# A change to a kernel

A Trainium2 kernel in raw Bass. Each change is traced through the code before it is run; then its result is given, and at the end why.

## The inputs

From the reference program:

~~~python
kernel_name = 'mk_dlrm_tower_d1_rec_r8_5430c8'
~~~

The reference program's inputs, by name, type and shape:

~~~text
dense_ctx: float32 [512, 16]
ids: int32 [512, 39]
tbl_0: float32 [1250, 16]
tbl_1: float32 [1250, 16]
tbl_2: float32 [1000, 16]
tbl_3: float32 [12500, 16]
tbl_4: float32 [125000, 16]
tbl_5: float32 [1250, 16]
tbl_6: float32 [1000, 16]
tbl_7: float32 [12500, 16]
tbl_8: float32 [12500, 16]
tbl_9: float32 [125000, 16]
tbl_10: float32 [125000, 16]
tbl_11: float32 [125000, 16]
tbl_12: float32 [12500, 16]
tbl_13: float32 [125000, 16]
tbl_14: float32 [1250, 16]
tbl_15: float32 [1250, 16]
tbl_16: float32 [1000, 16]
tbl_17: float32 [125000, 16]
tbl_18: float32 [1000, 16]
tbl_19: float32 [1250, 16]
tbl_20: float32 [12500, 16]
tbl_21: float32 [125000, 16]
tbl_22: float32 [1000, 16]
tbl_23: float32 [125000, 16]
tbl_24: float32 [1000, 16]
tbl_25: float32 [12500, 16]
tbl_26: float32 [1000, 16]
tbl_27: float32 [1000, 16]
tbl_28: float32 [12500, 16]
tbl_29: float32 [1250, 16]
tbl_30: float32 [1250, 16]
tbl_31: float32 [125000, 16]
tbl_32: float32 [1000, 16]
tbl_33: float32 [1000, 16]
tbl_34: float32 [1250, 16]
tbl_35: float32 [1250, 16]
tbl_36: float32 [1000, 16]
tbl_37: float32 [1250, 16]
tbl_38: float32 [1250, 16]
W_top1: float32 [400, 512]
b_top1: float32 [512]
W_top2: float32 [512, 256]
b_top2: float32 [256]
W_top3: float32 [256, 1]
L0_rec_W0: float32 [128, 1521]
L0_rec_b0: float32 [128]
L0_rec_W1: float32 [128, 4992]
L0_rec_b1: float32 [128]
L0_rec_W2: float32 [128, 4992]
L0_rec_b2: float32 [128]
~~~

## The kernel

This version passes the check below. Parts that the changes do not touch are left out, as marked.

~~~python
import concourse.bass as bass
from concourse import mybir
from contextlib import ExitStack
import numpy as np
F32 = mybir.dt.float32
F32R = mybir.dt.float32r
I32 = mybir.dt.int32
ALU = mybir.AluOpType
ACT = mybir.ActivationFunctionType
AX = mybir.AxisListType
VOCAB = [1250, 1250, 1000, 12500, 125000, 1250, 1000, 12500, 12500, 125000, 125000, 125000, 12500,
         125000, 1250, 1250, 1000, 125000, 1000, 1250, 12500, 125000, 1000, 125000, 1000, 12500, 1000,
         1000, 12500, 1250, 1250, 125000, 1000, 1000, 1250, 1250, 1000, 1250, 1250]
B, NF, D, H = 512, 39, 16, 128
CTX = 16
T1, T2 = 512, 256
P = 128
TB = P // D
TG = 4
GB = TB * TG
NG = B // GB
NJ = 40
PG = 2
# ... lines 24 to 38 stand in the diff
D_SLOTS, V_SLOTS, G_SLOTS = ([k for k in range(NBK) if KIND[k] == x] for x in "DVG")
assert len(V_SLOTS) == 3 and len(G_SLOTS) == 3 and LAST4 in G_SLOTS[0:2]
N_ACT = len(V_SLOTS) + len(G_SLOTS)
STEPS = [(5, 5), (6, 6), (7, 7), (9, 9), ('V', 9), ('G', 9), ('A', 9), ('F', 9), ('H', 9)]
DONE, n = {}, 0
for what, _ in STEPS:
# ... lines 45 to 96 stand in the diff
            return es.enter_context(nc.sbuf_tensor(name, shape, dt))
        def pb(name):
            return es.enter_context(nc.psum_tensor(name, [P, 512], F32))
        def sem(name):
# ... lines 101 to 114 stand in the diff
        sv = [scaled[:, i, :] for i in range(3)]
        sg = [scaled[:, 3 + i, :] for i in range(3)]
        gsum = [scaled[:, 6 + i, :] for i in range(2)]
        acc = sb("acc", [P, 512])
        acc_b = sb("acc_b", [P, 512])
        x2 = sb("x2", [P, 2, H])
        rows = [sb("rows", [P, QF, D]), sb("rows_second", [P, QF, D])]
# ... lines 122 to 128 stand in the diff
        first_sb = sb("first_sb", [P, QF], I32)
        idx = sb("idx", [P, 2, QF], I32)
        ident = sb("ident", [P, P])
        bmask = sb("bmask", [P, TB])
# ... lines 133 to 163 stand in the diff
        s_gadd = sem("s_gadd")
        s_chain = sem("s_chain")
        s_outer = sem("s_outer")
        s_outer_sb = sem("s_outer_sb")
        s_w2 = sem("s_w2")
# ... lines 169 to 175 left out
        s_h1ps = sem("s_h1ps")
        s_h1 = sem("s_h1")
        s_h2ps = sem("s_h2ps")
        s_h2 = sem("s_h2")
        s_yps = sem("s_yps")
# ... lines 181 to 238 stand in the diff
        @block.sync
        def _(sp):
            sp.dma_start(ids_sb[:, :], ids).then_inc(s_ids, 16)
            sp.dma_start(first_sb[:, :], first_row).then_inc(s_ids, 16)
            sp.dma_start(ident[:, :], ident_in).then_inc(s_const, 16)
            sp.dma_start(bmask[:, :], bmask_in).then_inc(s_const, 16)
            sp.dma_start(bias[:, 0:1], b0).then_inc(s_const, 16)
            sp.dma_start(bias[:, 1:2], b2).then_inc(s_const, 16)
            sp.dma_start(bias[:, 4:8], bt1).then_inc(s_const, 16)
            sp.dma_start(bias[:, 8:10], bt2).then_inc(s_const, 16)
            sp.dma_start(bias[:, 10:12], wt3).then_inc(s_const, 16)
            sp.dma_start(sg[G_SLOTS.index(LAST4)][:, 3 * H:4 * H], b1.broadcast_to((P, H))).then_inc(s_const, 16)
# ... lines 251 to 258 stand in the diff
            sp.dma_start(wt2_sb, wt2).then_inc(s_top, 16)
            sp.dma_start(ctx_sb[:, :], ctx_t).then_inc(s_top, 16)
            sp.wait_ge(s_ysb, 1)
            sp.dma_start(out, acc[0:1, 0:B]).then_inc(s_out, 16)
# ... lines 263 to 280 stand in the diff
                if k < 4:
                    for i in range(4):
# ... lines 283 to 292 stand in the diff
                        last = nc.tensor.transpose(
                            ps[:, t * 2 * HALF1:t * 2 * HALF1 + HALF1 + QF],
# ... lines 295 to 321 stand in the diff
                pe.wait_ge(s_chain, count(g, TG * CHAIN, (t + 1) * CHAIN))
                pe.wait_ge(s_embd, n + 1)
                if not (isinstance(n, int) and n == 0):
                    pe.wait_ge(s_outer_sb, n)
                nc.tensor.matmul(ps_g[:, 0:TB * NJ], x2[:, t % 2, :],
                                 embd[:, :, :].rearrange("p b j -> p (b j)"),
                                 start=True, stop=True).then_inc(s_outer, 1)
# ... lines 329 to 349 stand in the diff
                        pe.wait_ge(s_x1, count(g, 2, 1))
                    if not (first and s < YB):
                        tb, kb = divmod((s - YB) % NS, NBK)
                        gb = g if s >= YB else g - 1
                        if KIND[kb] == "D":
                            pe.wait_ge(s_chain, count(gb, TG * CHAIN, tb * CHAIN + DONE[kb]))
                        else:
                            n = sum(KIND[i] != "D" for i in range(kb + 1))
                            pe.wait_ge(s_scaled, count(gb, TG * N_ACT, tb * N_ACT + n))
                    f, m = fields_of(k)
                    o = y[s % YB][:, 0:m * H]
                    if first and t == 0:
                        pe.wait_ge(s_w1lo, k + 1)
                    hi = x1_hi[:, par, t * P:(t + 1) * P]
                    lo = x1_lo[:, par, t * P:(t + 1) * P]
                    nc.tensor.matmul(o, hi, w_hi[:, f * H:(f + m) * H], start=True, stop=False)
# ... lines 366 to 382 stand in the diff
                body(pair * 2 + 2, 0)
            body(NG - 1, 1, last=True)
            def h1_early(m):
                c = slice(m * P, (m + 1) * P)
                nc.tensor.matmul(h1_ps[m][:, :], wt1_sb[:, 0, c], x_sum0, start=True, stop=False)
# ... lines 388 to 399 stand in the diff
            for m in range(4):
                nc.tensor.matmul(h1_ps[m][:, :], wt1_sb[:, 1, m * P:(m + 1) * P], outer[:, NF, :],
                                 start=False, stop=False)
            def fields3(j, half, start=False, stop=False):
                pe.wait_ge(s_w2lo, j + 3)
# ... lines 405 to 421 left out
            for m in range(2):
                for c in range(4):
                    pe.wait_ge(s_h1, c + 1)
                    last = nc.tensor.matmul(h2_ps[m][:, :], wt2_sb[:, c, m * P:(m + 1) * P], scaled[:, c, :],
                                            start=(c == 0), stop=(c == 3))
                last.then_inc(s_h2ps, 1)
            for c in range(2):
                pe.wait_ge(s_h2, c + 1)
                last = nc.tensor.matmul(ps_g[0:1, :], bias[:, 10 + c:11 + c], scaled[:, 6 + c, :],
                                        start=(c == 0), stop=(c == 1))
# ... lines 432 to 461 stand in the diff
                if y_before is not None:
# ... lines 463 to 470 stand in the diff
                nc.scalar.copy(outer[:, :, bass.ds(n * TB, TB)],
                               ps_g[:, 0:TB * NJ].rearrange("p (b j) -> p j b", b=TB)).then_inc(s_outer_sb, 1)
# ... lines 473 to 492 stand in the diff
                        outer_out(g if t else g - 1, (t - 1) % TG)
# ... lines 494 to 500 stand in the diff
                    if KIND[k] == "V":
                        v = V_SLOTS.index(k)
                        dst = sv[v]
                        if not fresh:
                            after = DONE[D_SLOTS[0]] if v == 0 else DONE["V"]
                            act.wait_ge(s_chain, count(g, TG * CHAIN, (t - 1) * CHAIN + after))
                    else:
                        v = G_SLOTS.index(k)
                        dst = sg[v]
                        if not fresh:
                            act.wait_ge(s_gadd, count(g, TG * 2, (t - 1) * 2 + (1 if v < 2 else 2)))
                    for i in range(m):
                        last_i = nc.scalar.mul(dst[:, i * H:(i + 1) * H], y[s % YB][:, i * H:(i + 1) * H],
                                               embs[:, par, t, f + i:f + i + 1])
# ... lines 515 to 533 stand in the diff
                body(pair * 2 + 1, 1)
                body(pair * 2 + 2, 0)
            act.wait_ge(s_x1, 2 * NG)
            nc.scalar.activation(x_sum0, z0[:, :], ACT.Identity, bias=b0x, scale=1.0).then_inc(s_z, 1)
            body(NG - 1, 1, last=True)
            outer_out(NG - 1, TG - 1)
            def high3(j, half, free=None):
# ... lines 541 to 543 left out
                nc.scalar.copy(w2_hi_flat[:, c], w2_raw[:, bass.ds(j * H, 3 * H)]).then_inc(s_w2hi, 1)
                for i in range(3):
                    nc.scalar.copy(o_hi[3 * half + i],
                                   outer_flat[:, bass.ds((j + i) * B, B)]).then_inc(s_ohi, 1)
            act.wait_ge(s_w2, 16)
            act.wait_ge(s_l0, NCH * NG)
            act.wait_ge(s_outer_sb, NG * TG)
            act.wait_ge(s_y, NS * NG)
# ... lines 552 to 557 left out
            act.wait_ge(s_l2, NF)
            nc.scalar.activation(x_sum2, ps_x1[:, :], ACT.Identity, bias=b2x, scale=1.0).then_inc(s_z, 1)
            for m in range(4):
                act.wait_ge(s_h1ps, m + 1)
                nc.scalar.activation(scaled[:, m, :], h1_ps[m][:, :], ACT.Relu, bias=bias[:, 4 + m:5 + m],
                                     scale=1.0).then_inc(s_h1, 1)
            for m in range(2):
                act.wait_ge(s_h2ps, m + 1)
                nc.scalar.activation(scaled[:, 6 + m, :], h2_ps[m][:, :], ACT.Relu, bias=bias[:, 8 + m:9 + m],
# ... lines 567 to 589 stand in the diff
                                               in1=x1_hi[:, par, :].bitcast(F32), op0=ALU.add,
                                               op1=ALU.subtract).then_inc(s_x1, 1)
                nc.vector.reduce_sum(z0[:, bass.ds(g1 * GB, GB)],
                                     ps_x1[:, :].rearrange("p (b d) -> p b d", d=D),
                                     axis=AX.X).then_inc(s_x1, 1)
            def body(g, par, first=False, last=False):
                for s in range(NS):
                    t, k = divmod(s, NBK)
                    base = t * CHAIN
                    def chained(n):
# ... lines 600 to 612 stand in the diff
                            bank = y[(t * NBK + step) % YB]
                            dve.wait_ge(s_y, count(g, NS, t * NBK + step + 1))
                            start = step == D_SLOTS[0]
                            if start:
                                a = sum(KIND[i] != "D" for i in range(V_SLOTS[0] + 1))
                                dve.wait_ge(s_scaled, count(g, TG * N_ACT, t * N_ACT + a))
                            for i in range(m):
# ... lines 620 to 624 left out
                                nc.vector.scalar_tensor_tensor(
                                    out=acc[:, b], in0=bank[:, b], scalar=embs[:, par, t, f + i:f + i + 1],
                                    in1=sv[0][:, b] if start else acc[:, b],
                                    op0=ALU.mult, op1=ALU.add).then_inc(s_chain, 1)
                        elif step == "V":
                            a = sum(KIND[i] != "D" for i in range(V_SLOTS[2] + 1))
                            dve.wait_ge(s_scaled, count(g, TG * N_ACT, t * N_ACT + a))
                            chained(0)
                            nc.vector.tensor_tensor(acc_b[:, :], sv[1], sv[2], ALU.add).then_inc(s_chain, 1)
                        elif step == "G":
                            dve.wait_ge(s_gadd, count(g, TG * 2, t * 2 + 2))
                            chained(DONE["V"])
                            nc.vector.tensor_tensor(acc_b[:, :], acc_b[:, :], gsum[1],
                                                    ALU.add).then_inc(s_chain, 1)
                        elif step == "A":
                            chained(DONE["G"])
                            nc.vector.tensor_tensor(acc[:, :], acc[:, :], acc_b[:, :],
                                                    ALU.add).then_inc(s_chain, 1)
                        elif step == "F":
                            chained(DONE["A"])
                            nc.vector.tensor_tensor(acc_b[:, 0:256], acc[:, 0:256], acc[:, 256:512],
                                                    ALU.add).then_inc(s_chain, 1)
                        else:
                            chained(DONE["F"])
                            tile_before = count(g, TG, t - 1)
                            if not (isinstance(tile_before, int) and tile_before <= 0):
# ... lines 651 to 661 stand in the diff
                nc.vector.tensor_tensor(w_lo[:, c], w1_raw[:, c], w_hi[:, c].bitcast(F32),
# ... lines 663 to 685 stand in the diff
                body(pair * 2 + 2, 0)
            body(NG - 1, 1, last=True)
            def low3(j, half):
                for i in range(3):
                    dve.wait_ge(s_ohi, j + (i + 1))
                    nc.vector.tensor_tensor(o_lo[3 * half + i], outer_flat[:, bass.ds((j + i) * B, B)],
                                            o_hi[3 * half + i].bitcast(F32), ALU.subtract).then_inc(s_olo, 1)
# ... lines 693 to 697 left out
        def _(pool):
            def row_numbers(at, buffer):
                pool.sem_inc(s_pool_passed)
                nc.gpsimd.tensor_tensor(idx[:, buffer, :], ids_sb[:, bass.ds(at, QF)], first_sb[:, :],
                                        ALU.add).then_inc(s_idx, 2)
            def gather(buffer, i):
# ... lines 704 to 706 left out
                ).then_inc(s_rows[buffer], 16)
            def block_diagonal(g, par, t):
# ... lines 709 to 711 left out
                nc.gpsimd.tensor_tensor(embd[:, :, :],
                                        embs[:, par, t, :].unsqueeze(1).broadcast_to((P, TB, NJ)),
                                        bmask[:, :].unsqueeze(2).broadcast_to((P, TB, NJ)),
                                        ALU.mult).then_inc(s_embd, 1)
            def add(g, t, which, first):
                slot = G_SLOTS[which + 1]
                a = sum(KIND[i] != "D" for i in range(slot + 1))
                pool.wait_ge(s_scaled, count(g, TG * N_ACT, t * N_ACT + a))
                if which == 0:
                    if not (first and t == 0):
                        pool.wait_ge(s_gadd, count(g, TG * 2, t * 2))
                    nc.gpsimd.tensor_tensor(gsum[0], sg[0], sg[1], ALU.add).then_inc(s_gadd, 1)
                else:
                    pool.wait_ge(s_gadd, count(g, TG * 2, t * 2 + 1))
                    if not (first and t == 0):
# ... lines 727 to 733 stand in the diff
                        block_diagonal(g, par, i)
                    elif what == "add":
                        add(g, i // 2, i % 2, first)
                    elif last:
                        continue
# ... lines 739 to 763 stand in the diff
                body(pair * 2 + 1, 1)
                body(pair * 2 + 2, 0)
            body(NG - 1, 1, last=True)
            pool.wait_ge(s_rows[0], 16 * QF * (NIDX // PG - 1) - 16 * (QF - N_EVEN))
            def weights3(j, half, threes):
                c = slice(3 * half * H, 3 * (half + 1) * H)
                pool.wait_ge(s_w2hi, threes)
                pool.sem_inc(s_pool_passed)
                nc.gpsimd.tensor_tensor(w2_lo_flat[:, c], w2_raw[:, bass.ds(j * H, 3 * H)],
                                        w2_hi_flat[:, c].bitcast(F32), ALU.subtract).then_inc(s_w2lo, 3)
# ... lines 774 to 777 left out
def _layout(inputs):
# ... lines 779 to 782 left out
    ids = ids.reshape(NIDX // PG, GB2, 2, QF).transpose(2, 1, 0, 3).reshape(P, NIDX // PG * QF)
    first = np.zeros(NJ, np.int32)
    first[0:NF] = np.cumsum([0] + VOCAB[:-1])
    first_row = np.repeat(first.reshape(2, 1, QF), GB2, axis=1).reshape(P, QF)
# ... lines 787 to 802 stand in the diff
        return w.reshape(H, NF, H).transpose(2, 1, 0).reshape(H, NF * H)
    return [
        ("table", table), ("ids_g", ids), ("first_row", first_row), ("ident_c", ident), ("bmask_c", bmask),
        ("w0a", chunks(w0a, NCH).reshape(P, NCH * H)), ("w0b", chunks(w0b, NCH).reshape(P, NCH * H)),
# ... lines 807 to 814 left out
def kernel(**inputs):
    import concourse.bacc as bacc
    from concourse.bass_utils import run_bass_kernel_spmd
    nc = bacc.Bacc("TRN2", target_bir_lowering=False, num_devices=1)
    arrays, args = {}, []
    for name, a in _layout(inputs):
        a = np.ascontiguousarray(a)
# ... lines 822 to 827 stand in the diff
~~~

## The check

Each version is built for the chip and then run in the instruction-level simulator with its race detector on. The run must end, and the outputs must be finite and agree with the reference within bounds. A version can fail by a data race, a semaphore race, a deadlock, NaN or inf, wrong values, a read of memory that it has not written, or a refusal by the build. The simulator fills memory that was never written with NaN and refuses most reads of bytes that still belong to an earlier tile. The race detector takes semaphore waits and drains, with what follows from them, as order. Queue order serves between TensorE's matmuls and transposes, except in the row-tile case below; on another engine it does not order a compute instruction's write after an earlier compute instruction's read, whatever the distance. It also counts as data races, when nothing orders them, two engines on one PSUM bank and 32-partition quadrant, reads included; two matmuls from different row tiles of one tiling mode into one bank and quadrant; and two Pool instructions in which different Q7 cores both read or both write the same 16 partitions, the cores being counted from each operand's start partition. A wait on an engine's compute instruction covers its earlier compute instructions. Most reads of SBUF or PSUM bytes last written under another tensor's name are refused, padding included.

## Change 1, to the kernel above

~~~diff
--- before.py
+++ after.py
@@ -24,15 +24,15 @@
 GB2 = PG * GB
 QF = NJ // 2
 HALF1 = 32
+NSH = 3
 NCH = 7
-FBLOCKS = [(0, 7), (7, 7), (14, 7), (21, 6), (27, 6), (33, 6)]
-BLOCK_PAIRS = [m * (NF - a) for a, m in FBLOCKS]
-BLOCK_ENDS = [sum(BLOCK_PAIRS[:i + 1]) for i in range(len(FBLOCKS))]
-NPAIR = BLOCK_ENDS[-1]
-assert (NCH - 1) * P < NPAIR <= NCH * P
+PP = NF * NSH
+XROWS = 2 * NF - 20
+XBASE = [17 - NSH * c for c in range(NCH - 1)] + [0]
+SHIFTS = [[19 - base - r for r in range(NSH)] for base in XBASE]
 NBK = 10
 NS = TG * NBK
-YB = 4
+YB = 5
 KIND = "GGVVGDDDVD"
 FIELDS4 = [2, 9, 3, 1, 0, 4, 5, 6, 7, 8]
 LAST4 = FIELDS4.index(9)
@@ -45,52 +45,32 @@
     n += 4 if what in D_SLOTS else 1
     DONE[what] = n
 CHAIN = n
-T_AT = {0: 4, 1: 8, 2: 10, 3: 17, 4: 20, 5: 28, 6: 28}
-M_AT = {0: 8, 1: 15, 2: 18, 3: 22, 4: 27, 5: 33, 6: 33}
-E_AT = {0: 0, 1: 2, 2: 5, 3: 9, 4: 16}
-PE_AT = {(what, i): slot for what, at in (("T", T_AT), ("E", E_AT), ("M", M_AT)) for i, slot in at.items()}
-COPY_AT = 5
-E4_ODD = 0
+E_AT = {4: 7, 0: 10, 1: 12, 2: 15, 3: 18}
+M_AT = {0: 9, 1: 13, 2: 16, 3: 20, 4: 24, 5: 28, 6: 32}
 ACT_LEAD = 1
-DVE_LAG = 1
-X1_ACT, X1_DVE = 33, 35
-N_EVEN = 10
-POOL_BOTH = {("diagonal", t): t * NBK + [8.1, 8.1, 8.1, 8.1][t] for t in range(TG)}
-POOL_BOTH |= {("add", 2 * t + w): t * NBK + [5.5, 7.5][w] for t in range(TG) for w in range(2)}
-GATHER_EVEN = [11, 12, 12, 13, 16, 20, 20, 26, 33, 35]
-GATHER_ODD = [2, 5, 5, 6, 8, 21, 21, 23, 23, 24]
-PAIRS_EVEN, PAIRS_ODD = [22.9, 26, 30, 30], [10, 15, 28, 36.9]
-POOL_AT = [POOL_BOTH | {("gather", i): GATHER_EVEN[i] for i in range(N_EVEN)}
-           | {("pairs", t): PAIRS_EVEN[t] for t in range(TG)},
-           POOL_BOTH | {("gather", N_EVEN + i): GATHER_ODD[i] for i in range(QF - N_EVEN)}
-           | {("pairs", t): PAIRS_ODD[t] for t in range(TG)}]
-def extras(shift=0, kinds="TEM"):
-    at = {}
-    for (what, i), s in sorted(PE_AT.items(), key=lambda x: x[1]):
-        if what in kinds:
-            at.setdefault(max(0, s + shift), []).append((what, i))
-    return at
-def with_extras(shift, kinds):
-    even = extras(shift, kinds)
-    odd = {s: [e for e in es if e[0] != "E"] for s, es in even.items()}
-    if "E" in kinds:
-        odd.setdefault(max(0, E4_ODD + shift), []).insert(0, ("E", 4))
-    return [even, odd]
-PE_EXTRA, ACT_EXTRA, DVE_EXTRA = with_extras(0, "TEM"), with_extras(-ACT_LEAD, "TE"), with_extras(DVE_LAG, "T")
+X1_ACT, X1_DVE = 34, 36
 G_SLOT = 7
 G_ACT = 7
-UNITS = [[e for s in range(NS) for e in extra.get(s, []) if e[0] in "TE"] for extra in PE_EXTRA]
-NU = [len(units) for units in UNITS]
-assert NU[0] % 2 == 0 and NU[1] % 2 == 0
-PRO = [("E", k, 0) for k in range(5)] + [("T", 0, 0), ("T", 1, 0), ("E", 4, 1)]
-PRO += [("T", c, 0) for c in range(2, NCH)]
-PRO_UNITS = [(what, i) for what, i, _ in PRO]
-NPU = len(PRO_UNITS)
+POOL_BOTH = {("diagonal", t): t * NBK + 8.1 for t in range(TG)}
+POOL_BOTH |= {("add", 2 * t + w): t * NBK + [5.5, 7.5][w] for t in range(TG) for w in range(2)}
+POOL_BOTH |= {("product", c): M_AT[c] - 5.1 for c in range(NCH)}
+N_EVEN = 10
+GATHER_EVEN = [19, 20, 22, 23, 26, 30, 31, 34, 37, 39]
+GATHER_ODD = [0, 2, 3, 5, 9, 13, 16, 20, 22, 26]
+POOL_AT = [POOL_BOTH | {("gather", i): GATHER_EVEN[i] for i in range(N_EVEN)},
+           POOL_BOTH | {("gather", N_EVEN + i): GATHER_ODD[i] for i in range(QF - N_EVEN)}]
+EVEN_E = [4, 0, 1, 2, 3]
+ODD_E = [4]
 NIDX = NG + 2 * PG
+def units(par):
+    return EVEN_E if par == 0 else ODD_E
+def pe_extra(s, par):
+    es = [("E", i) for i in units(par) if E_AT[i] == s]
+    return es + [("M", c) for c in range(NCH) if M_AT[c] == s]
 def count(g, per_group, within):
     return g * per_group + within
 def build(nc, table, ids, first_row, ident_in, bmask_in, w0a, w0b, w1, w2, b0, b1, b2,
-          wt1, wt1c, bt1, wt2, bt2, wt3, ctx_t, out):
+          wt1, wt1c, bt1, wt2, bt2, wt3, ctx_t, xt, out):
     es = ExitStack()
     with es:
         def sb(name, shape, dt=F32):
@@ -101,14 +81,12 @@
             return es.enter_context(nc.semaphore(name))
         w_hi = sb("w_hi", [P, NF * H], F32R)
         w_lo = sb("w_lo", [P, NF * H], F32R)
-        w0_hi = sb("w0_hi", [P, NCH, H], F32R)
-        w0_lo = sb("w0_lo", [P, NCH, H], F32R)
+        w0s = sb("w0s", [P, NCH, H])
         outer = sb("outer", [P, NJ, B])
         outer_flat = outer[:, :, :].rearrange("p j b -> p (j b)")
-        pairs = sb("pairs", [P, 2, TG, NPAIR])
-        pairs_flat = pairs[:, :, :, :].rearrange("p a t n -> p (a t n)")
-        pt_hi = sb("pt_hi", [P, 2, 512], F32R)
-        pt_lo = sb("pt_lo", [P, 2, 512], F32R)
+        xa = sb("xa", [P, 2, 512])
+        xb = sb("xb", [P, 2, NCH, 512])
+        xb_flat = xb[:, :, :, :].rearrange("p a c n -> p (a c n)")
         x1_hi = sb("x1_hi", [P, 2, 512], F32R)
         x1_lo = sb("x1_lo", [P, 2, 512], F32R)
         scaled = sb("scaled", [P, 8, 512])
@@ -122,7 +100,6 @@
         emb_t = sb("emb_t", [P, GB2, D])
         emb_t_flat = emb_t[:, :, :].rearrange("p b d -> p (b d)")
         ctx_sb = sb("ctx_sb", [CTX, B])
-        emb = sb("emb", [P, 2, TG, NJ])
         embs = sb("embs", [P, 2, TG, NJ])
         embd = sb("embd", [P, TB, NJ])
         ids_sb = sb("ids_sb", [P, NIDX // PG * QF], I32)
@@ -133,31 +110,27 @@
         z0 = sb("z0", [P, B])
         bias = sb("bias", [P, 16])
         y = [pb(f"y{i}") for i in range(YB)]
-        scr = [pb(f"scr{i}") for i in range(2)]
+        scr = pb("scr")
         ps_x1 = pb("ps_x1")
         ps_g = pb("ps_g")
         s_ids = sem("s_ids")
         s_const = sem("s_const")
         s_w0 = sem("s_w0")
         s_w1 = sem("s_w1")
-        s_w0sum = sem("s_w0sum")
-        s_w0hi = sem("s_w0hi")
-        s_w0lo = sem("s_w0lo")
         s_w1hi = sem("s_w1hi")
         s_w1lo = sem("s_w1lo")
-        s_ones = sem("s_ones")
         s_idx = sem("s_idx")
         s_rows = [sem("s_rows"), sem("s_rows_second")]
         s_zero = sem("s_zero")
         s_unit = sem("s_unit")
         s_unit_act = sem("s_unit_act")
-        s_lo = sem("s_lo")
-        s_pairs = sem("s_pairs")
-        s_block = sem("s_block")
+        s_w0sum = sem("s_w0sum")
+        s_xt = sem("s_xt")
+        s_ab = [[sem(f"s_ab{par}_{c}") for c in range(NCH)] for par in range(2)]
+        s_prod = sem("s_prod")
         s_l0 = sem("s_l0")
         s_x1hi = sem("s_x1hi")
         s_x1 = sem("s_x1")
-        s_embs = sem("s_embs")
         s_embd = sem("s_embd")
         s_y = sem("s_y")
         s_scaled = sem("s_scaled")
@@ -181,58 +154,37 @@
         s_ysb = sem("s_ysb")
         s_out = sem("s_out")
         s_pe_passed = sem("s_pe_passed")
+        s_sp_passed = sem("s_sp_passed")
         s_pool_passed = sem("s_pool_passed")
-        w2_raw = pairs_flat[:, 0:NF * H]
-        wt1_sb = pairs_flat[:, NF * H:NF * H + 3 * T1].rearrange("p (c n) -> p c n", c=3)
-        wt1c_sb = pairs_flat[0:CTX, NF * H + 3 * T1:NF * H + 4 * T1]
+        w2_raw = xb_flat[:, 0:NF * H]
+        wt1_sb = xb_flat[:, NF * H:NF * H + 3 * T1].rearrange("p (c n) -> p c n", c=3)
+        wt1c_sb = xb_flat[0:CTX, NF * H + 3 * T1:NF * H + 4 * T1]
         wt2_sb = emb_t_flat[:, 0:4 * T2].rearrange("p (c n) -> p c n", c=4)
         w1_raw = outer_flat[:, 0:NF * H]
         w0a_raw = outer_flat[:, NF * H:NF * H + NCH * H]
         w0b_raw = outer_flat[:, NF * H + NCH * H:NF * H + 2 * NCH * H]
-        w0s = outer_flat[:, NF * H + 2 * NCH * H:NF * H + 3 * NCH * H]
-        w0_hi_f = w0_hi[:, :, :].rearrange("p c h -> p (c h)")
-        w0_lo_f = w0_lo[:, :, :].rearrange("p c h -> p (c h)")
+        w0s_f = w0s[:, :, :].rearrange("p c h -> p (c h)")
         b0_c, b2_c, b0x, b2x = (bias[:, i:i + 1] for i in range(4))
-        N_PAIRS_ALL = NG * TG
-        def chunk_rows(c):
-            return min(P, NPAIR - c * P)
-        def blocks_of(c):
-            return 1 + sum(end < c * P + chunk_rows(c) for end in BLOCK_ENDS)
         def fields_of(k):
             return FIELDS4[k] * 4, min(4, NF - FIELDS4[k] * 4)
         def columns_of(k):
             f, m = fields_of(k)
             return slice(f * H, (f + m) * H)
         def unit_number(g, par, u):
-            return u if g is None else count(g, sum(NU) // 2, NPU + par * (NU[0] - sum(NU) // 2) + u)
+            return u if g is None else count(g, 3, 5 + 2 * par + u)
         def unit_bank(g, u):
-            return y[u % YB] if g is None else scr[u % 2]
-        def chunk_number(g, c):
-            return c if g is None else count(g, NCH, NCH + c)
-        def seq(g, par):
-            return PRO_UNITS if g is None else UNITS[par]
-        def prev_unit(g, par, u):
-            if g is None:
-                return (None, 0, u - YB) if u >= YB else None
-            if u >= 2:
-                return g, par, u - 2
-            if isinstance(g, int) and g == 0:
-                return None
-            return g - 1, 1 - par, NU[1 - par] - 2 + u
-        def pt_buffers(g, c):
-            if g is None:
-                return [(pt_hi[:, 0, :], pt_lo[:, 0, :]), (pt_hi[:, 1, :], pt_lo[:, 1, :]),
-                        (x1_hi[:, 1, :], x1_lo[:, 1, :])][c % 3]
-            return pt_hi[:, c % 2, :], pt_lo[:, c % 2, :]
-        def chunks_before(units, u):
-            return sum(e[0] == "T" for e in units[:u])
-        w2_hi, w2_lo = w0_hi, w0_lo
-        w2_hi_flat, w2_lo_flat = w0_hi_f, w0_lo_f
+            return y[u] if g is None else scr
+        def embs_ready(g, par):
+            return count(g, 3, 5 - 2 * par)
+        w2_hi = x1_hi[:, :, :].rearrange("p a n -> p (a n)")[:, 0:6 * H].rearrange("p (c h) -> p c h", c=6)
+        w2_lo = x1_lo[:, :, :].rearrange("p a n -> p (a n)")[:, 0:6 * H].rearrange("p (c h) -> p c h", c=6)
+        w2_hi_flat = x1_hi[:, :, :].rearrange("p a n -> p (a n)")
+        w2_lo_flat = x1_lo[:, :, :].rearrange("p a n -> p (a n)")
         o_hi = [w_hi[:, i * B:(i + 1) * B] for i in range(6)]
         o_lo = [w_lo[:, i * B:(i + 1) * B] for i in range(6)]
         x_sum0, x_sum2 = z0[:, :], scaled[:, 5, :]
-        h1_ps = [scr[0], scr[1], y[0], y[1]]
-        h2_ps = [y[2], y[3]]
+        h1_ps = [scr, y[0], y[1], y[2]]
+        h2_ps = [y[3], y[4]]
         def tiles_of(ps):
             return ps[:, 0:TG * 2 * HALF1].rearrange("p (t q f) -> p t q f", t=TG, q=2)[:, :, :, 0:QF]
         block = es.enter_context(nc.Block())
@@ -251,8 +203,48 @@
             sp.dma_start(w0a_raw, w0a).then_inc(s_w0, 16)
             sp.dma_start(w0b_raw, w0b).then_inc(s_w0, 16)
             sp.dma_start(w1_raw, w1).then_inc(s_w1, 16)
-            sp.wait_ge(s_pairs, N_PAIRS_ALL)
-            sp.wait_ge(s_unit, unit_number(NG - 1, 1, 0))
+            def spread():
+                q0 = emb_t[0:QF, :, :].rearrange("p b d -> p (b d)")
+                q1 = emb_t[HALF1:HALF1 + QF, :, :].rearrange("p b d -> p (b d)")
+                sp.dma_start(xt[19:39, :], q0).then_inc(s_xt, 16)
+                sp.dma_start(xt[39:59, :], q1).then_inc(s_xt, 16)
+                sp.dma_start(xt[0:16, :], q1[0:16, :]).then_inc(s_xt, 16)
+                sp.dma_start(xt[16:19, :], q1[16:19, :]).then_inc(s_xt, 16)
+            def fetch(par):
+                def rows_at(base, step):
+                    return bass.AP(xt.tensor, base * GB2 * D + par * 512,
+                                   [[GB2 * D, NF], [step * GB2 * D, NSH], [1, 512]])
+                sp.dma_start(xa[0:PP, par, :],
+                             rows_at(19, 0)).then_inc(s_ab[par][0], 16)
+                for c in range(NCH):
+                    sp.dma_start(xb[0:PP, par, c, :],
+                                 rows_at(XBASE[c], 1)).then_inc(s_ab[par][c], 16)
+            sp.wait_ge(s_unit_act, 4)
+            spread()
+            sp.wait_ge(s_xt, 64)
+            fetch(0)
+            fetch(1)
+            def even(g):
+                sp.wait_ge(s_unit_act, unit_number(g, 0, 5))
+                for c in range(NCH):
+                    sp.wait_ge(s_ab[1][c], count(g, 16, 32) if c == 0 else count(g, 8, 16))
+                sp.sem_inc(s_sp_passed)
+                spread()
+                sp.wait_ge(s_xt, count(g, 32, 128))
+                sp.wait_ge(s_l0, count(g, NCH, NCH))
+                sp.sem_inc(s_sp_passed)
+                fetch(0)
+            def odd(g):
+                sp.wait_ge(s_l0, count(g, NCH, NCH))
+                sp.sem_inc(s_sp_passed)
+                fetch(1)
+            even(0)
+            with sp.Fori(0, NG // 2 - 1) as pair:
+                odd(pair * 2 + 1)
+                even(pair * 2 + 2)
+            for c in range(NCH):
+                sp.wait_ge(s_ab[0][c], (NG // 2 + 1) * (32 if c == 0 else 16))
+            sp.wait_ge(s_l0, NCH * NG)
             sp.dma_start(w2_raw, w2).then_inc(s_w2, 16)
             sp.dma_start(wt1_sb, wt1).then_inc(s_top, 16)
             sp.dma_start(wt1c_sb, wt1c).then_inc(s_top, 16)
@@ -263,18 +255,9 @@
             sp.wait_ge(s_out, 16)
         @block.tensor
         def _(pe):
-            def free_unit(g, par, u):
-                before = prev_unit(g, par, u)
-                if before is None:
-                    return
-                bg, bpar, bu = before
-                units = seq(bg, bpar)
-                if units[bu][0] == "T":
-                    pe.wait_ge(s_lo, chunk_number(bg, chunks_before(units, bu)) + 1)
-                else:
-                    pe.wait_ge(s_unit_act, unit_number(bg, bpar, bu) + 1)
             def step_e(g, par, u, k, half, from_rows, rows_wait):
-                free_unit(g, par, u)
+                if g is not None:
+                    pe.wait_ge(s_unit_act, unit_number(g, par, u))
                 ps = unit_bank(g, u)
                 if k == 0:
                     pe.wait_ge(*rows_wait)
@@ -283,10 +266,9 @@
                         last = nc.tensor.transpose(ps[0:QF, i * P:(i + 1) * P], from_rows[:, :, 4 * k + i],
                                                    ident[:, :])
                 else:
-                    if half == 0:
-                        back = next(n for n in range(1, u + 1) if seq(g, par)[u - n] == ("E", 3))
-                        pe.wait_ge(s_unit_act, unit_number(g, par, u - back) + 1)
-                    if g is not None:
+                    if g is None:
+                        pe.wait_ge(s_unit_act, 4)
+                    else:
                         pe.sem_inc(s_pe_passed)
                     for t in range(TG):
                         b = half * GB + t * TB
@@ -295,27 +277,11 @@
                             emb_t[0:HALF1 + QF, b:b + TB, :].rearrange("p b d -> p (b d)"),
                             ident[0:HALF1 + QF, 0:HALF1 + QF])
                 last.then_inc(s_unit, 1)
-            def step_t(g, gpar, u, c, par, pairs_wait):
-                free_unit(g, gpar, u)
-                ps = unit_bank(g, u)
-                if g is None:
-                    pe.wait_ge(s_block, blocks_of(c))
-                elif c == 0:
-                    pe.wait_ge(s_pairs, pairs_wait)
-                n = chunk_rows(c)
-                for t in range(TG):
-                    last = nc.tensor.transpose(ps[0:n, t * P:(t + 1) * P], pairs[:, par, t, c * P:c * P + n],
-                                               ident[:, :])
-                last.then_inc(s_unit, 1)
-            def step_m(g, c, x1_free):
-                pe.wait_ge(s_lo, chunk_number(g, c) + 1)
+            def step_m(g1, par1, c, x1_free):
+                pe.wait_ge(s_prod, count(g1, NCH, c + 1))
                 if c == 0 and x1_free is not None:
                     pe.wait_ge(s_x1, x1_free)
-                n = chunk_rows(c)
-                hi, lo = pt_buffers(g, c)
-                nc.tensor.matmul(ps_x1[:, :], w0_hi[0:n, c, :], hi[0:n, :], start=(c == 0), stop=False)
-                nc.tensor.matmul(ps_x1[:, :], w0_lo[0:n, c, :], hi[0:n, :], start=False, stop=False)
-                nc.tensor.matmul(ps_x1[:, :], w0_hi[0:n, c, :], lo[0:n, :], start=False,
+                nc.tensor.matmul(ps_x1[:, :], w0s[0:PP, c, :], xb[0:PP, par1, c, :], start=(c == 0),
                                  stop=(c == NCH - 1)).then_inc(s_l0, 1)
             def outer_products(g, t):
                 n = count(g, TG, t)
@@ -329,21 +295,15 @@
             def body(g, par, first=False, last=False):
                 for s in range(NS):
                     t, k = divmod(s, NBK)
-                    extra = PE_EXTRA[par].get(s, [])
-                    if first and s <= YB:
-                        extra = [e for n in range(YB + 1) for e in PE_EXTRA[par].get(n, [])] if s == YB else []
-                    for what, i in extra:
-                        u = UNITS[par].index((what, i)) if what != "M" else None
+                    for what, i in pe_extra(s, par):
                         if last:
                             continue
-                        if what == "T":
-                            step_t(g, par, u, i, 1 - par, count(g, TG, TG))
-                        elif what == "E":
-                            step_e(g, par, u, i, par, rows[1 if first else 0],
+                        if what == "E":
+                            step_e(g, par, units(par).index(i), i, 1 - par, rows[1 if first else 0],
                                    (s_rows[1], 16 * QF) if first else
                                    (s_rows[0], count(g, 16 * QF // PG, 16 * QF)))
                         else:
-                            step_m(g, i, count(g, 2, 2))
+                            step_m(count(g, 1, 1), 1 - par, i, count(g, 2, 2))
                     if k == G_SLOT and (t or not first):
                         outer_products(g if t else g - 1, (t - 1) % TG)
                     if s == 0:
@@ -366,17 +326,11 @@
                     nc.tensor.matmul(o, hi, w_lo[:, f * H:(f + m) * H], start=False, stop=False)
                     nc.tensor.matmul(o, lo, w_hi[:, f * H:(f + m) * H], start=False, stop=True).then_inc(s_y, 1)
             pe.wait_ge(s_const, 8 * 16)
-            for u, (what, i, n) in enumerate(PRO):
-                if what == "E":
-                    step_e(None, 0, u, i, n, rows[0], (s_rows[0], 16 * QF))
-                else:
-                    if i == 0:
-                        pe.wait_ge(s_w0lo, 1)
-                    step_t(None, 0, u, i, 0, None)
-                    if i >= 2:
-                        step_m(None, i - 2, None)
-            step_m(None, NCH - 2, None)
-            step_m(None, NCH - 1, None)
+            for k in range(5):
+                step_e(None, 0, k, k, 0, rows[0], (s_rows[0], 16 * QF))
+            pe.wait_ge(s_w0sum, 1)
+            for c in range(NCH):
+                step_m(0, 0, c, None)
             body(0, 0, first=True)
             with pe.Fori(0, NG // 2 - 1) as pair:
                 body(pair * 2 + 1, 1)
@@ -388,12 +342,11 @@
                 nc.tensor.matmul(h1_ps[m][:, :], wt1c_sb[:, c], ctx_sb[:, :], start=False, stop=False)
             pe.wait_ge(s_top, 4 * 16)
             pe.wait_ge(s_z, 1)
-            pe.wait_ge(s_lo, NCH * NG)
             pe.wait_ge(s_unit_act, unit_number(NG - 1, 1, 0))
             h1_early(0)
-            h1_early(1)
             outer_products(NG - 1, TG - 1)
             pe.wait_ge(s_scaled, NG * TG * N_ACT)
+            h1_early(1)
             h1_early(2)
             h1_early(3)
             pe.wait_ge(s_outer_sb, NG * TG)
@@ -432,30 +385,26 @@
             last.then_inc(s_yps, 1)
         @block.scalar
         def _(act):
-            def unit(g, gpar, u, what, i, par):
+            def unit(g, gpar, u, i, par):
                 act.wait_ge(s_unit, unit_number(g, gpar, u) + 1)
                 ps = unit_bank(g, u)
-                if what == "T":
-                    n = chunk_number(g, i)
-                    if g is None:
-                        if i >= 3:
-                            act.wait_ge(s_l0, i - 2)
-                    else:
-                        act.wait_ge(s_l0, n - (1 if i >= 2 else i))
-                    r = chunk_rows(i)
-                    nc.scalar.copy(pt_buffers(g, i)[0][0:r, :], ps[0:r, :]).then_inc(s_unit_act, 1)
-                elif i < 4:
-                    if g is None and i == 0:
-                        act.wait_ge(s_zero, 1)
-                    for q in range(2):
+                if i < 4:
+                    if i == 0:
+                        if g is None:
+                            act.wait_ge(s_zero, 1)
+                        else:
+                            act.wait_ge(s_xt, count(g, 32, 64))
+                    for q, n in ((0, QF), (1, QF - 1)):
                         last = nc.scalar.copy(
-                            emb_t[q * HALF1:q * HALF1 + QF, :, 4 * i:4 * i + 4].rearrange("p b d -> p d b"),
-                            ps[0:QF, :].rearrange("p (d q b) -> p q d b", d=4, q=2)[:, q])
+                            emb_t[q * HALF1:q * HALF1 + n, :, 4 * i:4 * i + 4].rearrange("p b d -> p d b"),
+                            ps[0:n, :].rearrange("p (d q b) -> p q d b", d=4, q=2)[:, q])
                     last.then_inc(s_unit_act, 1)
                 else:
-                    if g is not None:
-                        act.wait_ge(s_embs, count(g, 1, 1))
-                    nc.scalar.copy(emb[:, par, :, :].rearrange("p t (q f) -> p t q f", q=2),
+                    if not (g is None or isinstance(g, int) and g == 0):
+                        act.wait_ge(s_embd, count(g, TG, 0))
+                        act.wait_ge(s_scaled, count(g, TG * N_ACT, 0))
+                        act.wait_ge(s_chain, count(g, TG * CHAIN, DONE["A"] - CHAIN))
+                    nc.scalar.copy(embs[:, par, :, :].rearrange("p t (q f) -> p t q f", q=2),
                                    tiles_of(ps)).then_inc(s_unit_act, 1)
             def x1_high(g, par, chunks, y_before):
                 act.wait_ge(s_l0, chunks)
@@ -463,8 +412,6 @@
                     act.wait_ge(s_y, y_before)
                 nc.scalar.activation(x1_hi[:, par, :], ps_x1[:, :], ACT.Identity, bias=b0_c,
                                      scale=1.0).then_inc(s_x1hi, 1)
-            def copy_embs(par):
-                nc.scalar.copy(embs[:, par, :, 0:NF], emb[:, par, :, 0:NF]).then_inc(s_embs, 1)
             def outer_out(g, t):
                 n = count(g, TG, t)
                 act.wait_ge(s_outer, n + 1)
@@ -473,20 +420,9 @@
             def body(g, par, first=False, last=False):
                 for s in range(NS):
                     t, k = divmod(s, NBK)
-                    extra = ACT_EXTRA[par].get(s, [])
-                    if first and s <= 1:
-                        extra = [e for n in range(2) for e in ACT_EXTRA[par].get(n, [])] if s else []
-                    if s == COPY_AT and not last:
-                        if first:
-                            act.wait_ge(s_unit_act, PRO.index(("E", 4, 1)) + 1)
-                        else:
-                            act.wait_ge(s_embd, count(g, TG, 0))
-                            act.wait_ge(s_scaled, count(g, TG * N_ACT, 0))
-                            act.wait_ge(s_chain, count(g, TG * CHAIN, DONE["A"] - CHAIN))
-                        copy_embs(1 - par)
-                    for what, i in extra:
-                        if not last:
-                            unit(g, par, UNITS[par].index((what, i)), what, i, par)
+                    for i in units(par):
+                        if E_AT[i] - ACT_LEAD == s and not last:
+                            unit(g, par, units(par).index(i), i, 1 - par)
                     if s == X1_ACT and not last:
                         x1_high(g, 1 - par, count(g, NCH, 2 * NCH), count(g, NS, 0) if not first else None)
                     if k == G_ACT and (t or not first):
@@ -494,7 +430,7 @@
                     if KIND[k] == "D":
                         continue
                     if s == 0:
-                        act.wait_ge(s_embs, count(g, 1, 1))
+                        act.wait_ge(s_unit_act, embs_ready(g, par))
                     act.wait_ge(s_y, count(g, NS, s + 1))
                     f, m = fields_of(k)
                     fresh = first and t == 0
@@ -515,19 +451,14 @@
                     last_i.then_inc(s_scaled, 1)
             act.wait_ge(s_const, 8 * 16)
             nc.scalar.mul(bias[:, 2:4], bias[:, 0:2], float(D))
-            act.wait_ge(s_w0sum, 1)
-            nc.scalar.copy(w0_hi_f, w0s).then_inc(s_w0hi, 1)
             def weights_high(n):
                 act.wait_ge(s_w1, 16)
                 c = columns_of(n)
                 nc.scalar.copy(w_hi[:, c], w1_raw[:, c]).then_inc(s_w1hi, 1)
             for n in range(NBK):
                 weights_high(n)
-            for u, (what, i, n) in enumerate(PRO):
-                unit(None, 0, u, what, i, n)
-                if (what, i, n) == ("E", 4, 0):
-                    act.wait_ge(s_unit_act, u + 1)
-                    copy_embs(0)
+            for k in range(5):
+                unit(None, 0, k, k, 0)
             x1_high(None, 0, NCH, None)
             body(0, 0, first=True)
             with act.Fori(0, NG // 2 - 1) as pair:
@@ -567,23 +498,10 @@
                                      scale=1.0).then_inc(s_h2, 1)
             act.wait_ge(s_yps, 1)
             nc.scalar.copy(acc[0:1, 0:B], ps_g[0:1, :]).then_inc(s_ysb, 1)
-        def tile_pairs(eng, par, t, blocks=range(len(FBLOCKS))):
-            for i in blocks:
-                (a, m), at = FBLOCKS[i], BLOCK_ENDS[i] - BLOCK_PAIRS[i]
-                n = NF - a
-                last = eng.tensor_tensor(
-                    pairs[:, par, t, at:at + m * n].rearrange("p (j k) -> p j k", j=m),
-                    emb[:, par, t, a:a + m].unsqueeze(2).broadcast_to((P, m, n)),
-                    emb[:, par, t, a:NF].unsqueeze(1).broadcast_to((P, m, n)), ALU.mult)
-            return last
+        def product(eng, par, c):
+            return eng.tensor_tensor(xb[0:PP, par, c, :], xb[0:PP, par, c, :], xa[0:PP, par, :], ALU.mult)
         @block.vector
         def _(dve):
-            def chunk_low(g, par, c, u):
-                dve.wait_ge(s_unit_act, unit_number(g, par, u) + 1)
-                r = chunk_rows(c)
-                hi, lo = pt_buffers(g, c)
-                nc.vector.tensor_tensor(lo[0:r, :], unit_bank(g, u)[0:r, :], hi[0:r, :].bitcast(F32),
-                                        ALU.subtract).then_inc(s_lo, 1)
             def x1_low(g1, par):
                 dve.wait_ge(s_x1hi, count(g1, 1, 1))
                 nc.vector.scalar_tensor_tensor(out=x1_lo[:, par, :], in0=ps_x1[:, :], scalar=b0_c,
@@ -600,13 +518,10 @@
                         v = count(g, TG * CHAIN, base + n)
                         if not (isinstance(v, int) and v <= 0):
                             dve.wait_ge(s_chain, v)
-                    for what, i in DVE_EXTRA[par].get(s, []):
-                        if not last:
-                            chunk_low(g, par, i, UNITS[par].index((what, i)))
                     if s == X1_DVE and not last:
                         x1_low(g + 1, 1 - par)
                     if s == 0:
-                        dve.wait_ge(s_embs, count(g, 1, 1))
+                        dve.wait_ge(s_unit_act, embs_ready(g, par))
                     for step in [w for w, at in STEPS if at == k]:
                         if step in D_SLOTS:
                             f, m = fields_of(step)
@@ -651,11 +566,10 @@
                                 dve.wait_ge(s_outer, tile_before)
                             nc.vector.tensor_tensor(x2[:, t % 2, :], acc_b[:, 0:H], acc_b[:, H:2 * H],
                                                     ALU.add).then_inc(s_chain, 1)
-            nc.vector.memset(emb_t[:, :, :], 0.0).then_inc(s_zero, 1)
+            nc.vector.memset(emb_t[0:HALF1, :, :], 0.0)
+            nc.vector.memset(emb_t[HALF1:2 * HALF1, :, :], 1.0).then_inc(s_zero, 1)
             dve.wait_ge(s_w0, 32)
-            nc.vector.tensor_tensor(w0s, w0a_raw, w0b_raw, ALU.add).then_inc(s_w0sum, 1)
-            dve.wait_ge(s_w0hi, 1)
-            nc.vector.tensor_tensor(w0_lo_f, w0s, w0_hi_f.bitcast(F32), ALU.subtract).then_inc(s_w0lo, 1)
+            nc.vector.tensor_tensor(w0s_f, w0a_raw, w0b_raw, ALU.add).then_inc(s_w0sum, 1)
             def weights_low(n):
                 dve.wait_ge(s_w1hi, n + 1)
                 c = columns_of(n)
@@ -663,23 +577,10 @@
                                         ALU.subtract).then_inc(s_w1lo, 1)
             for n in range(NBK):
                 weights_low(n)
-            dve.wait_ge(s_unit_act, PRO.index(("E", 4, 0)) + 1)
-            c = 0
-            for i in range(len(FBLOCKS)):
-                while c < NCH and blocks_of(c) < i:
-                    chunk_low(None, 0, c, PRO.index(("T", c, 0)))
-                    c += 1
-                for t in range(TG):
-                    last = tile_pairs(nc.vector, 0, t, [i])
-                last.then_inc(s_block, 1)
-            for c in range(c, NCH - 1):
-                chunk_low(None, 0, c, PRO.index(("T", c, 0)))
-            dve.wait_ge(s_unit_act, PRO.index(("E", 4, 1)) + 1)
-            tile_pairs(nc.vector, 1, 0).then_inc(s_pairs, 1)
-            chunk_low(None, 0, NCH - 1, PRO.index(("T", NCH - 1, 0)))
+            for c in range(NCH):
+                dve.wait_ge(s_ab[0][c], 32 if c == 0 else 16)
+                product(nc.vector, 0, c).then_inc(s_prod, 1)
             x1_low(0, 0)
-            for t in range(1, TG):
-                tile_pairs(nc.vector, 1, t).then_inc(s_pairs, 1)
             body(0, 0, first=True)
             with dve.Fori(0, NG // 2 - 1) as pair:
                 body(pair * 2 + 1, 1)
@@ -727,7 +628,7 @@
                         pool.wait_ge(s_chain, count(g, TG * CHAIN, (t - 1) * CHAIN + DONE["G"]))
                     nc.gpsimd.tensor_tensor(gsum[1], gsum[0], sg[2], ALU.add).then_inc(s_gadd, 1)
             def body(g, par, first=False, last=False):
-                pool.wait_ge(s_embs, count(g, 1, 1))
+                pool.wait_ge(s_unit_act, embs_ready(g, par))
                 pool.sem_inc(s_pool_passed)
                 for (what, i), _ in sorted(POOL_AT[par].items(), key=lambda x: x[1]):
                     if what == "diagonal":
@@ -739,25 +640,22 @@
                     elif what == "gather":
                         if i == 0:
                             if not first:
-                                pool.wait_ge(s_unit, unit_number(g, par, UNITS[par].index(("E", 3))) + 1)
+                                pool.wait_ge(s_unit, unit_number(g, par, units(par).index(3)) + 1)
                             row_numbers(count(g, QF // PG, 2 * QF), 0)
                             pool.wait_ge(s_idx, count(g, 1, 6))
                             pool.sem_inc(s_pool_passed)
                         gather(0, i)
                     else:
-                        if i == 0:
-                            pool.wait_ge(s_unit_act, unit_number(g, par, UNITS[par].index(("E", 4))) + 1)
-                            pool.wait_ge(s_unit, NPU if first else
-                                         unit_number(g - 1, 1 - par, UNITS[1 - par].index(("T", NCH - 1))) + 1)
-                        tile_pairs(nc.gpsimd, par, i).then_inc(s_pairs, 1)
-            nc.gpsimd.memset(embs[:, :, :, NF:NJ], 1.0).then_inc(s_ones, 1)
+                        pool.wait_ge(s_ab[1 - par][i], count(g, 16, 32) if i == 0 and par == 0 else
+                                     count(g, 16, 48) if i == 0 else
+                                     count(g, 8, 16) if par == 0 else count(g, 8, 24))
+                        product(nc.gpsimd, 1 - par, i).then_inc(s_prod, 1)
             pool.wait_ge(s_ids, 32)
             for buffer in range(2):
                 row_numbers(buffer * QF, buffer)
                 pool.wait_ge(s_idx, 2 * (buffer + 1))
                 for i in range(QF):
                     gather(buffer, i)
-            pool.wait_ge(s_ones, 1)
             pool.wait_ge(s_const, 8 * 16)
             body(0, 0, first=True)
             with pool.Fori(0, NG // 2 - 1) as pair:
@@ -787,16 +685,21 @@
     ident = np.eye(P, dtype=np.float32)
     bmask = np.repeat(np.eye(TB, dtype=np.float32), D, axis=0)
     w0 = a["L0_rec_W0"].reshape(H, NF, NF)
-    w0a = np.zeros((NCH * P, H), w0.dtype)
-    w0b = np.zeros((NCH * P, H), w0.dtype)
-    at = 0
-    for f, m in FBLOCKS:
-        n = NF - f
-        w0a[at:at + m * n] = w0[:, f:f + m, f:].reshape(H, m * n).T
-        other = w0[:, f:, f:f + m].transpose(2, 1, 0).copy()
-        other[:, 0:m] = 0
-        w0b[at:at + m * n] = other.reshape(m * n, H)
-        at += m * n
+    w0a = np.zeros((NCH, P, H), w0.dtype)
+    w0b = np.zeros((NCH, P, H), w0.dtype)
+    done = set()
+    for c in range(NCH):
+        for r, shift in enumerate(SHIFTS[c]):
+            if shift in done:
+                continue
+            done.add(shift)
+            for j in range(NF):
+                k = (j - shift) % NF
+                w0a[c, NSH * j + r] = w0[:, j, k]
+                if shift:
+                    w0b[c, NSH * j + r] = w0[:, k, j]
+    assert done == set(range(NF // 2 + 1))
+    w0a, w0b = w0a.reshape(NCH * P, H), w0b.reshape(NCH * P, H)
     def chunks(x, n):
         return x.reshape(n, P, -1).transpose(1, 0, 2)
     def by_field(w):
@@ -822,6 +725,7 @@
         arrays[f"in_{name}"] = a
         args.append(nc.dram_tensor(f"in_{name}", a.shape, mybir.dt.from_np(a.dtype), kind="ExternalInput").ap())
     res = nc.dram_tensor("out_0", (1, B), F32, kind="ExternalOutput").ap()
-    build(nc, *args, res)
+    xt = nc.dram_tensor("xt", (XROWS + 1, GB2 * D), F32).ap()
+    build(nc, *args, xt, res)
     r = run_bass_kernel_spmd(nc, [arrays], core_ids=[0])
     return r.results[0]["out_0"].reshape(B, 1)
~~~

### Trace

1. Hunks in order.
- Constants: NSH=3, PP=117, XBASE, SHIFTS, YB 4→5, new E_AT, M_AT, Pool slots, `units`, `pe_extra`.
- Buffers: w0_hi/lo, pairs, pt_hi/lo and emb go; w0s, xa, xb and DRAM xt come. `scr` becomes one bank.
- Semaphores: s_lo, s_pairs, s_block, s_embs, s_ones, s_w0hi and s_w0lo go; s_xt, s_ab[2][7], s_prod and s_sp_passed come.
- Aliases: w2_raw, wt1_sb, wt1c_sb in xb; w2_hi/lo in x1_hi/lo; h1_ps and h2_ps rebanked.
- SP: `spread`, `fetch`, `even`, `odd`.
- PE: `step_e`, `step_m` (fp32, 117 rows), prologue, tail order.
- ACT: `unit` writes embs directly; `copy_embs` goes.
- DVE: two memsets, w0s, seven prologue products on s_prod.
- Pool: products in each body, also on s_prod.
- Host: w0a/w0b by cyclic shift; xt has 59 rows of 1024.

2. Is the space legal? Removed bytes per partition: 7168 + 28416 (NPAIR=888) + 8192 + 1280 = 45056. Added: 3584 + 4096 + 28672 = 36352. SBUF shrinks. PSUM holds y0..y4, scr, ps_x1, ps_g: 8 banks exactly. xb_flat has 7168 floats and the tail aliases end at 7040. x1_hi flat has 1024 and w2_hi takes 768.

3. Is the algebra right? XBASE is [17,14,11,8,5,2,0], so the shifts are 2,1,0 / 5,4,3 / ... / 17,16,15 / 19,18,17. Together they cover 0..19; the repeat of 17 gets zero weight. xt row r holds field (r−19) mod 39: rows 19..38 are fields 0..19, 39..57 are 20..38, 0..18 are 20..38 again. Partition 3j+r reads row base+j+r, hence field j−shift. The highest row is 17+38+2=57. Since 39 is odd, each unordered pair occurs once in shifts 1..19. Values are right.

4. Unit numbering. `count(g, 3, 5 + 2 * par + u)`: g=0 gives 5..9, g=1 gives 10, g=2 gives 11..15. The last is 51, and the tail waits for 45+7=52. `embs_ready`: g=0→5, g=1→6, g=2→11, each the E4 that writes that group's embs. Consistent.

5. Does the removed ones memset leave embs column 39 unwritten? Rows 32..63 of emb_t are set to 1.0, and ACT overwrites only `n = QF - 1` rows of the second half. Row 51 stays 1.0 and is transposed into column 39. Rows 20..31 are zero. Both memsets precede s_zero, for which E0 waits.

6. Can ACT overwrite embs while it is still read? For g>0 it waits for s_embd 4g, s_scaled, and s_chain through the previous tile's "A", past every D step. For g=0 embs[1] has no reader yet.

7. emb_t and xt reuse. ACT's E0 waits s_xt ≥ 32g+64: 64 at g=0, 128 at g=2, the number of spreads then finished. SP's `even(g)` waits s_unit_act ≥ 3g+10 and every s_ab[1][c]. Are fetch(0)'s reads of xt ordered before the next spread? ACT passes `x1_high(None, 0, NCH, None)`, s_l0 ≥ 7, before the units of body(0); in steady state the previous body's x1_high does it.

8. fetch counts. fetch(0) runs at the prologue and even 0..14, nine times, matching `(NG // 2 + 1)`. fetch(1) runs eight times. Pool waits for s_ab[1][0] at 32 for g=0 and 64 for g=2, and s_ab[0][0] at 64 for g=1. These agree. xa and xb are refilled only after the matching s_l0 count: 7 for even(0), 14 for odd(1), 21 for even(2).

9. The source AP of fetch is [39,3,512] against a [117,512] destination, with equal element counts of 59904. The Trainium skill does not say whether the builder wants equal shapes, so this stays open. Partitions come from dim 0 on the SBUF side, as needed.

10. Now s_prod, which has two incrementers. DVE prologue: for each c, `dve.wait_ge(s_ab[0][c], ...)` then `product(nc.vector, 0, c).then_inc(s_prod, 1)`. Pool: `product(nc.gpsimd, 1 - par, i).then_inc(s_prod, 1)`. PE consumes s_prod ≥ c+1 for group 0, which assumes the first seven increments are DVE's. What keeps Pool's first increment behind DVE's seventh?

11. Pool's path to it: s_ids, s_idx, gathers, s_const, then body(0) with `pool.wait_ge(s_unit_act, embs_ready(g, par))` = 5. The smallest key in POOL_AT[0] is product 0 at 9−5.1=3.9, ahead of add 0 at 5.5 (which would wait on s_scaled) and all gathers (from 19). So the first work item is product(0) on xb par 1, behind s_ab[1][0] ≥ 32 alone.

12. Does s_unit_act ≥ 5 imply the DVE products? ACT's five prologue units wait for s_zero, s_w1, s_const and s_unit; PE's five transposes wait for s_rows and s_unit_act 4. None waits for s_prod or s_l0, and x1_high comes after the units. Does s_ab[1][0] imply them? SP issues fetch(0) and fetch(1) back to back after s_xt ≥ 64, with no wait between. So neither does.

13. Numbers for the failing order. DVE must first do w0s and ten weights_low, then its products. If it has done c=0..5 (s_prod=6) and Pool finishes product 0 of group 1, s_prod is 7. PE's wait for c=6 passes while DVE is still writing xb[0:117,0,6,:]. Different increments can meet the same wait. The removed code gated Pool: its even pairs stood at 22.9, after adds that wait on s_scaled, and waited s_unit ≥ NPU. From the second body on only Pool increments, so the fault lies in the prologue.

14. Remaining places. y0..y4 in body(0) are free because s_x1 follows ACT's units. Tail: with YB=5 the last tile's DVE slots use y0,y1,y2,y4; `outer_products(NG-1, TG-1)` waits for the whole s_chain before h1_early(1), and s_scaled covers y3. w2_hi over x1_hi follows s_y ≥ 640. wt1_sb over xb follows s_l0 ≥ 112 and the last fetch(0).

15. Progress: ACT at s=6 waits for PE's extra at s=7; PE needs only slots 0 and 1 released for matmuls 5 and 6. No cycle appears.

16. Ranking. The unordered DVE and Pool increments of s_prod exist on every schedule, as no chain joins them, and meet in the prologue before any later fault. The data race on xb chunk 6 is its consequence; the semaphore itself is the nearer report. The DMA shape is a lesser doubt. Forecast: a semaphore race on s_prod.

Verdict before the run: it fails with a semaphore race (chance of passing: 14 in 100).

### Result

The version failed with a semaphore race.

~~~text
SemaphoreRace: Pool (I-4025) increments semaphore 128:s_prod from 7 to 8 and is not ordered after PE (I-225)'s wait for it >= 1, which can be met by DVE (I-2585) (incremented it to 1) and also by this update: on hardware the wait may pass after either.
~~~

## Trying a fix

Steps 10 to 13 found this: Pool's I-4025 is `product(nc.gpsimd, 1 - par, i)` in body(0), unordered with PE's I-225 waiting for `s_prod` >= 1, which DVE's I-2585 meets. Pool needs a prologue gate; `s_l0` >= `NCH` puts it after all seven PE waits.

~~~diff
--- before.py
+++ after.py
@@ -658,4 +658,5 @@
                     gather(buffer, i)
             pool.wait_ge(s_const, 8 * 16)
+            pool.wait_ge(s_l0, NCH)
             body(0, 0, first=True)
             with pool.Fori(0, NG // 2 - 1) as pair:
~~~

PE's seventh prologue matmul raises `s_l0` to 7 only after its waits for `s_prod` 1 to 7, so every Pool increment follows them. No cycle arises: the prologue matmuls need DVE's products and gathers that Pool has already issued. From body(0) on, Pool alone raises `s_prod`. The main risk is a fault hidden behind this early report, in the refills of `xb` or the reuse of `xt`; the recounted waits there agree. Chance of passing: 72 in 100.

The patched version passed the check.

The pass confirms that one wait on `s_l0` ends the semaphore race and adds no deadlock; the patched version was not run on a chip. It cures the fault: Pool's first increment now follows every wait that DVE's seven meet. It gives up the overlap of Pool's first product with PE's prologue matmuls; the add that follows waits on `s_scaled`, and so on those matmuls, in any case. A wait for `s_prod` >= `NCH` at the same place would order enough, since Pool's increments would then follow the seven that PE's waits counted; that version was not run.

## Why change 1 failed

For a wait for at least a count, an increment that it did not count, but that could meet it in place of one that it counted, is safe only when ordered after the wait, or after the increments that it counted. Pool's first product had neither order.

In the kernel before the change, DVE and Pool shared `s_pairs` safely. PE's first wait on it came ahead of the slot 4 matmul, and Pool's pairs came after adds that needed that matmul through `s_scaled`.

A chip would be exposed too. The Trainium skill's overview says that engines run in parallel and synchronize only through semaphores. With Pool ahead, PE could read an `xb` chunk before DVE had multiplied it; that schedule was not run.

The trace in hindsight. Steps 10 to 13 decided it, and they hold. Step 13 worked the case on PE's last prologue wait, while the run reported the same defect on the first. Step 1 gives Pool products in each body, but the last body skips them at `elif last:`.

Recounting confirms 888 pairs, 45056 and 36352 bytes, 52 units, nine and eight fetches, and `s_l0` 112.

Step 9 left the DMA shape open. The build accepted it, and the patched version passes with those lines unchanged. The data race on `xb` in steps 13 and 16 has the same root; the message printed names only the semaphore race.

To carry over. When two engines raise one semaphore, check that each increment that a wait does not count, but that could meet it in place of one that it counted, is ordered after that wait, or after the increments that it counted. Here the later Pool slots, behind adds that waited on `s_scaled`, had supplied that order, and the change lost it.
